# A change to a kernel

A Trainium2 kernel in Tile for eight cores. Each change is traced through the code before it is run; then its result is given, and at the end why.

## The inputs

From the reference program:

~~~python
kernel_name = 'mk_sandwich_d1_jaxref_r4_3895c6'
_drawn_inputs = setup_float32
def setup_float32(seed: int=0):
    np.random.seed(seed)
    _w = jnp.asarray
    def _L0_attn_setup():
        import jax, jax.numpy as jnp
        import numpy as np
        import math
        B, S, D = (4, 512, 256)
        H = 16
        HD = D // H
        DL = 64
        LAMBDA_DECAY = 0.01
        key = jax.random.key(0)
        ks = jax.random.split(key, 8)
        sc = lambda fan_in: 1.0 / math.sqrt(fan_in)
        return {'x': jax.random.normal(ks[0], (B, S, D), dtype=jnp.float32), 'W_q': jax.random.normal(ks[1], (D, D), dtype=jnp.float32) * sc(D), 'W_k': jax.random.normal(ks[2], (D, D), dtype=jnp.float32) * sc(D), 'W_v': jax.random.normal(ks[3], (D, D), dtype=jnp.float32) * sc(D), 'W_o': jax.random.normal(ks[4], (D, D), dtype=jnp.float32) * sc(D), 'W_down_kv': jax.random.normal(ks[5], (D, DL), dtype=jnp.float32) * sc(D), 'W_up_k': jax.random.normal(ks[6], (DL, D), dtype=jnp.float32) * sc(DL), 'W_up_v': jax.random.normal(ks[7], (DL, D), dtype=jnp.float32) * sc(DL)}
    _L0_attn_in = _L0_attn_setup()
    def _L0_ffn_setup():
        import jax, jax.numpy as jnp
        import numpy as np
        HIDDEN = 256
        N_ROUTED = 16
        N_SHARED = 2
        TOP_K = 2
        MID_R = HIDDEN // 4
        MID_S = HIDDEN // 2
        key = jax.random.key(0)
        ks = jax.random.split(key, 8)
        s = 0.02
        return {'x': jax.random.normal(ks[0], (2, 256, HIDDEN), dtype=jnp.float32), 'router_w': jax.random.normal(ks[1], (HIDDEN, N_ROUTED), dtype=jnp.float32) * s, 'wg_r': jax.random.normal(ks[2], (N_ROUTED, HIDDEN, MID_R), dtype=jnp.float32) * s, 'wu_r': jax.random.normal(ks[3], (N_ROUTED, HIDDEN, MID_R), dtype=jnp.float32) * s, 'wd_r': jax.random.normal(ks[4], (N_ROUTED, MID_R, HIDDEN), dtype=jnp.float32) * s, 'wg_s': jax.random.normal(ks[5], (N_SHARED, HIDDEN, MID_S), dtype=jnp.float32) * s, 'wu_s': jax.random.normal(ks[6], (N_SHARED, HIDDEN, MID_S), dtype=jnp.float32) * s, 'wd_s': jax.random.normal(ks[7], (N_SHARED, MID_S, HIDDEN), dtype=jnp.float32) * s}
    _L0_ffn_in = _L0_ffn_setup()
    _d = {'L0_attn_x': _L0_attn_in['x'], 'L0_attn_W_q': _L0_attn_in['W_q'], 'L0_attn_W_k': _L0_attn_in['W_k'], 'L0_attn_W_v': _L0_attn_in['W_v'], 'L0_attn_W_o': _L0_attn_in['W_o'], 'L0_attn_W_down_kv': _L0_attn_in['W_down_kv'], 'L0_attn_W_up_k': _L0_attn_in['W_up_k'], 'L0_attn_W_up_v': _L0_attn_in['W_up_v'], 'L0_ffn_router_w': _L0_ffn_in['router_w'], 'L0_ffn_wg_r': _L0_ffn_in['wg_r'], 'L0_ffn_wu_r': _L0_ffn_in['wu_r'], 'L0_ffn_wd_r': _L0_ffn_in['wd_r'], 'L0_ffn_wg_s': _L0_ffn_in['wg_s'], 'L0_ffn_wu_s': _L0_ffn_in['wu_s'], 'L0_ffn_wd_s': _L0_ffn_in['wd_s']}
    _x0 = _d['L0_attn_x']
    _d['L0_attn_x'] = jax.random.normal(jax.random.fold_in(jax.random.key(0), 1), (2, 2048, 256), dtype=_x0.dtype)
    del _x0
    return _d
def setup_float32(seed=0):
    import zlib
    import numpy as np
    out = dict(_drawn_inputs(seed))
    spreads = {}
    factors = {}
    for name, (base, spread) in spreads.items():
        noise = np.random.default_rng([zlib.crc32(name.encode()), seed]).standard_normal(out[name].shape)
        drawn = base * np.exp(spread * noise) if base else spread * noise
        out[name] = jnp.asarray(drawn.astype(out[name].dtype))
    for name, factor in factors.items():
        out[name] = (out[name] * factor).astype(out[name].dtype)
    return out
def setup_inputs():
    return {k: jnp.asarray(v).astype(jnp.bfloat16) for k, v in setup_float32(0).items()}
~~~

## The kernel

This version passes the check below. Parts that the changes do not touch are left out, as marked.

~~~python
import math
from contextlib import ExitStack
import ml_dtypes
import numpy as np
import concourse.bass as bass
from concourse import mybir
F32 = mybir.dt.float32
BF = mybir.dt.bfloat16
I32 = mybir.dt.int32
I16 = mybir.dt.int16
U32 = mybir.dt.uint32
ALU = mybir.AluOpType
ACTF = mybir.ActivationFunctionType
AX = mybir.AxisListType
# ... lines 15 to 19 left out
def _tables():
    t = np.zeros((4, 128, 12), np.float32)
    lq = math.log(1.0 / 16.0)
    for c in range(4):
        for p in range(128):
# ... lines 25 to 28 left out
            for r in (1, 2, 3):
                if c + r < 4:
                    row.append(0.0 if before else math.exp(-LAM * (512 * r - 511)))
                else:
                    row.append(math.exp(-LAM * (512 * (4 - r) - 511)) if before else 0.0)
            t[c, p, : len(row)] = row
    return t
def kernel(tc, ins, outs):
    nc = tc.nc
    np_bf = ml_dtypes.bfloat16
    x = ins["L0_attn_x"]
    out = outs[0]
    tab_d = nc.inline_tensor(_tables(), name="facs")
    ident_d = nc.inline_tensor(np.eye(128).astype(np_bf), name="ident_bf")
    identf_d = nc.inline_tensor(np.eye(128).astype(np.float32), name="ident_f32")
    jj, ii = np.meshgrid(np.arange(128), np.arange(128), indexing="ij")
    dm_d = nc.inline_tensor(np.exp(-2 * LAM * np.maximum(jj - ii, 0)).astype(np.float32), name="dmat")
    sel = np.zeros((16, 8, 128), np.float32)
    for m in range(8):
        sel[2 * m, m, :64] = 1
        sel[2 * m + 1, m, 64:] = 1
    sel_d = nc.inline_tensor(sel.reshape(16, 1024).astype(np_bf), name="selmat")
    blk = np.kron(np.eye(8), np.ones((16, 16))).astype(np.float32)
    blk_d = nc.inline_tensor(blk, name="blockmask")
# ... lines 53 to 59 stand in the diff
            work[0] += int(np.prod(o.shape[1:])) * k / 128 * m / 128
            nc.tensor.matmul(o, lhsT=lhsT, rhs=rhs, **kw)
        def tr(o, i, idt):
            work[0] += int(np.prod(o.shape[1:])) * i.shape[0] / 128
            nc.tensor.transpose(o, i, idt)
        def W(shape, dt, name):
            return wp.tile(shape, dt, name=name)
        xs = [W([128, 4, 256], BF, f"x{r}") for r in range(4)]
        pid = nc.sync.partition_id()
        def load_x(r):
            nc.sync.dma_start(
                out=xs[r][:],
                in_=x[0, bass.ds(((pid + r) % 4) * 512, 512), :].rearrange("(a p) d -> p a d", p=128),
            )
# ... lines 74 to 79 left out
        ident = W([128, 128], BF, "ident")
        identf = W([128, 128], F32, "identf")
# ... lines 82 to 86 left out
        nc.scalar.dma_start(out=ident[:], in_=ident_d[:, :])
# ... lines 88 to 98 left out
        wo = W([128, 2, 256], BF, "wo")
        rw = W([128, 2, 16], BF, "rw")
        wg = W([128, 2, 1280], BF, "wg")
        wu = W([128, 2, 1280], BF, "wu")
        wdn = W([128, 10, 256], BF, "wdn")
        selt = W([16, 1024], BF, "selt")
        nc.sync.dma_start(out=identf[:], in_=identf_d[:, :])
        nc.sync.dma_start(out=wo[:], in_=ins["L0_attn_W_o"][:, :].rearrange("(k p) n -> p k n", p=128))
        nc.sync.dma_start(out=rw[:], in_=ins["L0_ffn_router_w"][:, :].rearrange("(k p) e -> p k e", p=128))
        for dst, r_, s_ in ((wg, "L0_ffn_wg_r", "L0_ffn_wg_s"), (wu, "L0_ffn_wu_r", "L0_ffn_wu_s")):
# ... lines 109 to 117 left out
        nc.sync.dma_start(
            out=wdn[:, 0:8, :],
            in_=ins["L0_ffn_wd_r"][:, :, :].rearrange("e m d -> (e m) d").rearrange("(t p) d -> p t d", p=128),
        )
        nc.sync.dma_start(out=wdn[:, 8:10, :], in_=ins["L0_ffn_wd_s"][:, :, :].rearrange("n p d -> p n d"))
# ... lines 123 to 125 left out
        es.enter_context(
# ... lines 127 to 150 left out
        def banks(pool):
            def get(dt=F32):
                return pool.tile([128, 512 if dt == F32 else 1024], dt, name="w", tag="w")[:]
            return get
        def dup(ap):
            p = ap.shape[0]
            n = ap.shape[1] // 16
            return ap.rearrange("p (h d) -> p h d", d=16).unsqueeze(2).to_broadcast([p, n, 2, 16])
        def stats(blocks, name):
            n = len(blocks)
            st = sb.tile([128, n, 6], F32, name=name + "st", tag=f"st{n}", bufs=4)
            mv = sb.tile([128, n, 2], F32, name=name + "mv", tag=f"mv{n}", bufs=8)
            for i in range(n):
                nc.vector.bn_stats(st[:, i, :], blocks[i])
            for i in range(n):
                nc.vector.bn_aggr(mv[:, i, :], st[:, i, :])
            ve = sb.tile([128, n], F32, name=name + "ve", tag=f"ve{n}", bufs=4)
            nc.vector.tensor_scalar(ve[:], mv[:, :, 1], EPS, None, op0=ALU.add)
            rs = sb.tile([128, n], F32, name=name + "rs", tag=f"rs{n}", bufs=8)
            nc.gpsimd.tensor_tensor(rs[:], ve[:], mhalf[:, 0:n], op=ALU.pow)
            return mv, rs
        xns = [W([128, 4, 256], BF, f"xn{r}") for r in range(4)]
        xnT = [W([128, 2, 512], BF, f"xnT{r}") for r in range(4)]
# ... lines 174 to 176 left out
        def x_norm(r, a, eng):
            mv, rs = xst[r, a // 2]
            i = a % 2
            eng.tensor_scalar(
                xns[r][:, a, :], xs[r][:, a, :], mv[:, i, 0:1], rs[:, i : i + 1], op0=ALU.subtract, op1=ALU.mult
            )
        def x_trans(r, half, bk, copy):
            p = bk(BF)
            for k in range(2):
                for i in range(2):
                    a = 2 * half + i
                    tr(
                        p[:, k * 256 + i * 128 : k * 256 + i * 128 + 128], xns[r][:, a, k * 128 : (k + 1) * 128], ident[:]
                    )
            copy(
# ... lines 192 to 197 stand in the diff
        def proj(p, w, r, g, c0, c1):
            for k in range(2):
                mm(
                    p[:, 0 : c1 - c0],
                    lhsT=w[:, k, g * 128 : (g + 1) * 128],
                    rhs=xnT[r][:, k, c0:c1],
                    start=k == 0,
                    stop=k == 1,
                )
        def k_out(dst, p, c0, c1, col):
            nc.vector.scalar_tensor_tensor(
                dst, p, tab[:, col : col + 1], fack[:, c0:c1], op0=ALU.mult, op1=ALU.mult
            )
# ... lines 211 to 231 stand in the diff
                facq[:, c].unsqueeze(1).to_broadcast([128, 2, 256]),
                op=ALU.mult,
            )
        def prep_v(r, half, bk, copy):
            p = bk()
            for a in range(4):
                for k in range(2):
                    mm(
                        p[:, a * 128 : (a + 1) * 128],
                        lhsT=xnT[r][:, k, a * 128 : (a + 1) * 128],
                        rhs=wcv[:, k, half * 128 : half * 128 + 128],
# ... lines 243 to 248 stand in the diff
            )
        units = [
            [(a, g) for g in (0, 1) for a in (0, 1)],
            [(a, g) for g in (2, 3) for a in (0, 1)],
            [(2, g) for g in range(4)],
            [(3, g) for g in range(4)],
        ]
        order = []
        for u, pairs in enumerate(units):
            if u < 2:
                order += [(a, g, r, h) for r in range(4) for a, g in pairs for h in range(4)]
            else:
                order += [(a, g, r, h) for a, g in pairs for r in range(4) for h in range(4)]
        slot = {ag: (u, i) for u, pairs in enumerate(units) for i, ag in enumerate(pairs)}
        tiles = []
        while order:
            n = 3 - len(tiles) % 2
            tiles.append(order[:n])
            order = order[n:]
        accs = {}
        def qk(ps, t, ti):
            n = 3 - ti % 2
            s = ps.tile([128, n, 512], F32, name="s", tag=f"s{n}")
            pt = pp.tile([128, n, 512], BF, name="p", tag=f"p{n}")
            for kk in range(4):
                for i, (a, g, r, h) in enumerate(t):
# ... lines 275 to 280 left out
                    mm(
                        s[:, i, cols], lhsT=kt, rhs=qs[rows, g, a * 128 : (a + 1) * 128], start=True, stop=True
                    )
            own = [i for i, (a, g, r, h) in enumerate(t) if r == 0]
            while own:
                n = sum(1 for i in own if t[i][0] == t[own[0]][0])
                a, i = t[own[0]][0], own[0]
                v = s[:, i : i + n, a * 128 : (a + 1) * 128]
                nc.vector.tensor_tensor(v, v, dm[:].to_broadcast([128, n, 128]), op=ALU.mult)
                own = own[n:]
            nc.scalar.activation(pt[:, 0 : len(t), :], s[:, 0 : len(t), :], ACTF.Exp)
            return pt
        ready = {}
        def keep_warm(acc):
            for h in range(4):
                mm(
                    acc[32 * h : 32 * h + 32, :],
                    lhsT=zero[:, 0:32],
                    rhs=wck[:, 0, :],
                    start=False,
                    stop=False,
# ... lines 302 to 310 stand in the diff
                while n > 0 or credit[0] < -256:
                    keep_warm(accs[max(accs)])
                    credit[0] += work[0]
                    work[0] = 0
                    n -= 1
            flushed[0] = False
        ready = {}
        left = {u: 16 for u in range(4)}
        flushed = [False]
        def pv(t, pt, pool):
            for i, b in enumerate(t):
                a, g, r, h = b
                ready.setdefault((a, g, r), {})[h] = pt[:, i, :]
                if len(ready[a, g, r]) < 4:
                    continue
                u, c = slot[a, g]
                if u not in accs:
                    accs[u] = pool.tile([128, 512], F32, name="acc", tag="acc")
                    mm(accs[u][:], lhsT=zero[:], rhs=wck[:, 0, :], start=True, stop=False, skip_group_check=True)
                for kk in range(4):
                    for hh, p in ready[a, g, r].items():
                        mm(
# ... lines 333 to 339 left out
                del ready[a, g, r]
# ... lines 341 to 343 left out
                elif left[u] == 0:
                    flushed[0] = True
                    yield u, units[u]
        osb = [W([128, 256], BF, f"o_{a}") for a in range(4)]
        oexact = W([128, 4, 256], BF, "oexact")
        unsafe = W([128, 1], I32, "unsafe")
        def merge(a, c0, c1):
            nc.vector.copy_predicated(
                osb[a][:, c0:c1], unsafe[:].to_broadcast([128, c1 - c0]), oexact[:, a, c0:c1]
# ... lines 353 to 355 left out
        ones = W([128, 128], F32, "ones")
        def bound(hf, bk):
            gram = sb.tile([128, 2, 128], BF, name="gram", tag="gram")
            z = sb.tile([128, 1], F32, name="z", tag="z")
            p = bk()
            for j, w in enumerate((wq, wckc)):
                for k in range(2):
                    c = w[:, k, hf * 128 : (hf + 1) * 128]
                    mm(p[:, j * 128 : (j + 1) * 128], lhsT=c, rhs=c, start=k == 0, stop=k == 1)
            nc.vector.tensor_tensor(
                gram[:],
                p[:, 0:256].rearrange("p (j n) -> p j n", j=2),
                blk[:].unsqueeze(1).to_broadcast([128, 2, 128]),
                op=ALU.mult,
            )
            yield
            p = bk()
            for j in range(2):
                mm(p[:, j * 128 : (j + 1) * 128], lhsT=gram[:, j, :], rhs=gram[:, 1 - j, :], start=True, stop=True)
            t = sb.tile([128, 2, 128], F32, name="gg", tag="gg")
            nc.vector.tensor_copy(t[:, 0, :], p[:, 0:128])
            nc.vector.scalar_tensor_tensor(
                t[:, 1, :], t[:, 0, :], 1.0, p[:, 128:256], op0=ALU.mult, op1=ALU.mult, accum_out=z[:]
            )
            yield
# ... lines 381 to 386 stand in the diff
            mm(p[:, 0:2], lhsT=ones[:], rhs=safe[:], start=True, stop=True)
            cnt = W([128, 1], F32, "cnt")
            nc.vector.reduce_sum(cnt[:], p[:, 0:2], axis=AX.X)
            nc.vector.tensor_scalar(unsafe[:], cnt[:], 255.5, None, op0=ALU.is_lt)
        def exact(ps):
            after = W([128, 4, 512], I16, "every_2")
            dmT = W([128, 128], F32, "dmT")
            p = ps.tile([128, 512], F32, name="m0", tag="m0")
            nc.tensor.transpose(p[:, 0:128], dm[:, 0, :], identf[:])
            nc.vector.tensor_copy(dmT[:], p[:, 0:128])
            nc.vector.memset(km[:, :, 0:128], 0.0)
            for a in range(4):
                nc.vector.tensor_scalar(after[:, a, :], io512[:], 128.0 * a + 127.5, None, op0=ALU.is_gt)
            hmask = W([128, 4], F32, "hmask")
            for h in range(4):
                nc.vector.reduce_max(hmask[:, h : h + 1], identf[:, 32 * h : 32 * h + 32], axis=AX.X)
            P = W([128, 2048], BF, "every_0")
            PT = W([128, 16, 128], BF, "every_1")
            mx = W([128, 4], F32, "mxex")
            def head(a, g, h):
                q = sb.tile([128, 128], BF, name="qex", tag="qex")
                nc.vector.tensor_scalar(
# ... lines 409 to 412 left out
                    op0=ALU.mult,
                )
                s3 = ps.tile([128, 3, 512], F32, name="s", tag="s3")
                s2 = ps.tile([128, 2, 512], F32, name="s", tag="s2")
                for i, w in enumerate((kp, km)):
# ... lines 418 to 427 left out
                nc.vector.tensor_tensor(diag, diag, dmT[:], op=ALU.mult)
                nc.vector.reduce_max(mx[:, 0:1], own, axis=AX.X)
                nc.vector.reduce_max(mx[:, 1:2], s3[:].rearrange("p r n -> p (r n)"), axis=AX.X)
                nc.vector.tensor_scalar(mx[:, 0:1], mx[:, 0:1], mx[:, 1:2], -1.0, op0=ALU.max, op1=ALU.mult)
                nc.scalar.activation(P[:, 0:512], own, ACTF.Exp, bias=mx[:, 0:1])
                nc.scalar.activation(P[:, 512:2048], s3[:].rearrange("p r n -> p (r n)"), ACTF.Exp, bias=mx[:, 0:1])
                for i in range(2):
                    p = ps.tile([128, 1024], BF, name=f"m{i}", tag=f"m{i}")
                    for j in range(8):
                        b = 8 * i + j
                        nc.tensor.transpose(p[:, j * 128 : (j + 1) * 128], P[:, b * 128 : (b + 1) * 128], ident[:])
                    nc.vector.tensor_copy(PT[:, 8 * i : 8 * i + 8, :].rearrange("p j n -> p (j n)"), p[:])
                o = s2[:, 1, 0:32]
                for b in range(16):
                    v = vs[:, b, bass.ds(g * 4 + h, 1), :].rearrange("p o d -> p (o d)")
                    nc.tensor.matmul(o, lhsT=PT[:, b, :], rhs=v, start=b == 0, stop=b == 15)
                nc.vector.reciprocal(mx[:, 2:3], o[:, 16:17])
                nc.vector.tensor_scalar(
                    oexact[:, bass.ds(a, 1), bass.ds(g * 64 + h * 16, 16)].rearrange("p o d -> p (o d)"),
                    o[:, 0:16],
                    mx[:, 2:3],
                    None,
                    op0=ALU.mult,
                )
            with tc.For_i(0, 4) as a:
# ... lines 453 to 468 stand in the diff
            by = {}
            for i, (a, g) in enumerate(pairs):
                by.setdefault(a, []).append((i, g))
            for a, l in by.items():
                st = l[1][0] - l[0][0] if len(l) > 1 else 1
                m = len(l)
                i0, g0 = l[0]
                vv = p[:, 0:512].rearrange("p (c h d) -> p c h d", h=4, d=32)[:, i0 : i0 + st * (m - 1) + 1 : st, :, 0:16]
                rr = rc[:].rearrange("p (c h) -> p c h", h=4)[:, i0 : i0 + st * (m - 1) + 1 : st, :]
                nc.vector.tensor_tensor(
                    osb[a][:, g0 * 64 : (g0 + m) * 64].rearrange("p (c h d) -> p c h d", h=4, d=16),
                    vv,
                    rr.unsqueeze(3).to_broadcast([128, m, 4, 16]),
                    op=ALU.mult,
# ... lines 483 to 529 stand in the diff
                nc.vector.tensor_scalar(x2[:], xnb[a][:], mv[:, 0, 0:1], rs[:, 0:1], op0=ALU.subtract, op1=ALU.mult)
# ... lines 531 to 578 stand in the diff
            def silu2(gp, th):
                w = gp.shape[1]
                t1 = sb.tile([128, 512], BF, name="t1", tag="t1")
                nc.vector.scalar_tensor_tensor(t1[:, 0:w], th[:, 0:w], 1.0, gp, op0=ALU.add, op1=ALU.mult)
                return t1
# ... lines 584 to 618 stand in the diff
            for j in range(2):
                nc.vector.tensor_scalar(
                    cb[:, j, :], io16, idf[:, j : j + 1], wt[:, j : j + 1], op0=ALU.is_equal, op1=ALU.mult
# ... lines 622 to 642 stand in the diff
                    mm(
                        cp[:, i * 128 : (i + 1) * 128],
                        lhsT=selt[:, (m + i) * 128 : (m + i + 1) * 128],
                        rhs=combT[:, :],
                        start=True,
# ... lines 648 to 672 stand in the diff
            def finish(mv2, rs2):
                t0 = T([128, 256], F32, "t0")
                nc.vector.scalar_tensor_tensor(t0[:], y, rs2[:, 0:1], x1s[:], op0=ALU.mult, op1=ALU.add)
                nb = T([128, 1], F32, "nb")
                nc.vector.scalar_tensor_tensor(
                    nb[:], mv2[:, 0, 0:1], rs2[:, 0:1], mvs1[a][:], op0=ALU.mult, op1=ALU.add
                )
                fin = T([128, 256], BF, "fin")
                nc.vector.tensor_scalar(fin[:], t0[:], nb[:, 0:1], None, op0=ALU.subtract)
                every = T([128, 8, 256], BF, "every")
                with tc.collective(replica_groups=[list(range(8))], shared_outs=[every[:]], sems=1) as cc:
                    (recv,) = cc.sems
                    cc.remote_dma_broadcast_einops(every[:], fin[:], remote_sem=recv, repeat="R p f -> S p R f")
                    cc.wait_inc(recv, 16, acquire=[every[:]])
# ... lines 687 to 693 stand in the diff
            S.activation(warm[:], mhalf[:], ACTF.Exp)
            pj = bk()
            def warmup(n):
                for _ in range(n):
# ... lines 698 to 703 stand in the diff
            p = bk()
            for dt_ in range(2):
                for k in range(2):
                    o = p[:, dt_ * 256 + k * 128 : dt_ * 256 + (k + 1) * 128]
                    mm(o, lhsT=wk[:, k, dt_ * 128 : (dt_ + 1) * 128], rhs=ident[:], start=True, stop=False)
                    mm(o, lhsT=wv[:, k, dt_ * 128 : (dt_ + 1) * 128], rhs=ident[:], start=False, stop=True)
            S.copy(wkvT[:].rearrange("p a b -> p (a b)"), p)
            S.activation(fack[:], io512[:], ACTF.Exp, bias=tab[:, 3:4], scale=tab[:, 2:3])
            x_stats(0, 0)
            x_stats(0, 1)
            wcT = W([64, 256], BF, "wcT")
            warmup(2)
            p = bk()
            for dt_ in range(2):
                mm(p[0:64, 0:256], lhsT=wd[:, dt_, :], rhs=wkvT[:, dt_, :], start=dt_ == 0, stop=dt_ == 1)
            S.copy(wcT[:], p[0:64, 0:256])
            S.activation(facq[:], io512[:], ACTF.Exp, bias=tab[:, 1:2], scale=tab[:, 0:1])
            warmup(2)
            pw0, pw1, pwv = bk(), bk(), bk()
            mm(pw0, lhsT=wcT[:, 0:128], rhs=dup(wuk[:]), start=True, stop=True)
            mm(pw1, lhsT=wcT[:, 128:256], rhs=dup(wuk[:]), start=True, stop=True)
            S.copy(wck[:, 0, :], pw0)
            for a in range(4):
                x_norm(0, a, V)
            wq_dup(0)
            x_trans(0, 0, bk, S.copy)
            S.copy(wck[:, 1, :], pw1)
            x_trans(0, 1, bk, V.tensor_copy)
            for k in range(2):
                mm(
                    pwv[:, k * 256 : (k + 1) * 256], lhsT=wcT[:, k * 128 : (k + 1) * 128], rhs=wuv[:], start=True, stop=True
                )
# ... lines 736 to 743 stand in the diff
            S.copy(wcv[:].rearrange("p k n -> p (k n)"), pwv)
# ... lines 745 to 786 stand in the diff
                x_stats(r, half)
                for a in range(2):
# ... lines 789 to 852 stand in the diff
            while late:
                late.pop(0)()
~~~

## The check

Each version is built for the chip and then run in the instruction-level simulator with its race detector on. The run must end, and the outputs must be finite and agree with the reference within bounds. A version can fail by a data race, a semaphore race, a deadlock, NaN or inf, wrong values, a read of memory that it has not written, or a refusal by the build. The simulator fills memory that was never written with NaN and refuses most reads of bytes that still belong to an earlier tile. Tile gives a tile its slot at its first write; tiles of one tag take their slots in the order in which the code first writes them, while other ready work may be reordered; a deadlock over slots is found when the kernel is built.

## Change 1, to the kernel above

~~~diff
--- before.py
+++ after.py
@@ -53,7 +53,7 @@
     with ExitStack() as es:
         wp = es.enter_context(tc.sbuf_pool(name="wp", bufs=1))
         sb = es.enter_context(tc.sbuf_pool(name="sb", bufs=2))
-        pp = es.enter_context(tc.sbuf_pool(name="pp", bufs=4))
+        pp = es.enter_context(tc.sbuf_pool(name="pp", bufs=5))
         work = [0.0]
         def mm(o, lhsT, rhs, **kw):
             k, m = lhsT.shape[0], lhsT.free_size() if hasattr(lhsT, "free_size") else int(np.prod(lhsT.shape[1:]))
@@ -192,6 +192,13 @@
                 xnT[r][:, :, half * 256 : half * 256 + 256],
                 p[:, 0:512].rearrange("p (k n) -> p k n", k=2),
             )
+        def prep_x(r, bk):
+            p = bk(BF)
+            for k in range(2):
+                for a in range(4):
+                    tr(p[:, k * 512 + a * 128 : k * 512 + a * 128 + 128], xns[r][:, a, k * 128 : (k + 1) * 128], ident[:])
+            yield
+            nc.vector.tensor_copy(xnT[r][:].rearrange("p k n -> p (k n)"), p)
         wck = W([128, 2, 512], BF, "wck")
         wcv = W([128, 2, 256], BF, "wcv")
         wqd = W([128, 2, 512], BF, "wqd")
@@ -211,21 +218,25 @@
         def prep_k0(g, bk):
             p = bk()
             proj(p, wck, 0, g, 0, 512)
+            yield
             k_out(kp[:, g, 0:256], p[:, 0:256], 0, 256, 4)
             k_out(km[:, g, 128:512], p[:, 128:512], 128, 512, 5)
         def prep_k0_rest(g, bk):
             p = bk()
             proj(p, wck, 0, g, 256, 512)
+            yield
             k_out(kp[:, g, 256:512], p[:, 0:256], 256, 512, 4)
         def prep_k(r, g, bk):
             p = bk()
             proj(p, wck, r, g, 0, 512)
+            yield
             k_out(ko[:, g, r - 1, :], p, 0, 512, 5 + r)
         def prep_q(g0, half, bk):
             p = bk()
             c = slice(half * 256, half * 256 + 256)
             for g in range(2):
                 proj(p[:, g * 256 : (g + 1) * 256], wqd, 0, g0 + g, c.start, c.stop)
+            yield
             nc.vector.tensor_tensor(
                 qs[:, g0 : g0 + 2, c],
                 p.rearrange("p (g n) -> p g n", g=2),
@@ -243,6 +254,7 @@
                         start=k == 0,
                         stop=k == 1,
                     )
+            yield
             copy(
                 vs[:, 4 * r : 4 * r + 4, 8 * half : 8 * half + 8, 0:16],
                 p.rearrange("p (a h d) -> p a h d", a=4, d=16),
@@ -302,9 +314,9 @@
                     skip_group_check=True,
                 )
         credit = [0.0]
-        boost = {2: 2, 3: 2, 28: 2, 29: 2, 51: 3, 52: 2, 55: 3, 59: 2, 64: 3, 70: 3, 76: 3, 81: 3, 85: 2, 92: 3, 97: 3}
+        boost = {2: 2, 3: 2, 28: 2, 30: 2, 52: 2, 54: 2}
         def pace(ti):
-            credit[0] = min(credit[0] + work[0] - 1400, 600)
+            credit[0] = min(credit[0] + work[0] - 1300, 1300)
             work[0] = 0
             if accs and not flushed[0]:
                 n = boost.get(ti, 0)
@@ -381,6 +393,7 @@
             p = bk()
             mm(p[:, 0:1], lhsT=blk[:], rhs=z[:], start=True, stop=True)
             nc.vector.tensor_scalar(safe[:, hf : hf + 1], p[:, 0:1], (LIMIT / 16) ** 4, None, op0=ALU.is_le)
+            del p
             yield
         def verdict(bk):
             p = bk()
@@ -453,16 +466,15 @@
                 with tc.For_i(0, 4) as g:
                     with tc.For_i(0, 4) as h:
                         head(a, g, h)
-        def norm(u, pairs, bk, alone):
+        def norm(u, pairs, bk):
             c0, n = slot[pairs[0]][1], len(pairs)
             t = sb.tile([128, 512], F32, name="u", tag="u", bufs=5)
             nc.vector.tensor_copy(t[:, 0 : n * 128], accs[u][:, c0 * 128 : (c0 + n) * 128])
-            yield
-            yield
+            yield "p"
             p = bk()
             for i in range(n):
                 tr(p[:, i * 128 : (i + 1) * 128], t[:, i * 128 : (i + 1) * 128], identf[:])
-            yield
+            yield "v"
             v = p[:, 0 : n * 128].rearrange("p (h d) -> p h d", d=32)
             rc = sb.tile([128, 16], F32, name="rc", tag="rc")
             nc.vector.reciprocal(rc[:, 0 : 4 * n], v[:, :, 16])
@@ -483,47 +495,42 @@
                 )
                 if u:
                     merge(a, 0 if u == 1 else g0 * 64, (g0 + m) * 64)
-            yield
-            if alone:
-                yield
         xnb, x2Ts, es_, mvs1 = {}, {}, {}, {}
         late = []
         def front(blocks, bk):
             def T(a, shape, dt, name):
                 return W(shape, dt, f"{name}_{a}")
-            def turn_(src):
+            n = len(blocks)
+            def turn_(srcs):
                 p = bk(BF)
+                for i, src in enumerate(srcs):
+                    for k in range(2):
+                        c = i * 256 + k * 128
+                        tr(p[:, c : c + 128], src[:, k * 128 : (k + 1) * 128], ident[:])
+                return p
+            yield "p"
+            p = turn_([osb[a] for a in blocks])
+            yield "v"
+            oT = sb.tile([128, 2, 256], BF, name="oT", tag="oT")
+            nc.vector.tensor_copy(oT[:, 0:n, :].rearrange("p a n -> p (a n)"), p[:, 0 : n * 256])
+            del p
+            yield "p"
+            yb = bk()
+            ys = [yb[:, i * 256 : (i + 1) * 256] for i in range(n)]
+            for i in range(n):
                 for k in range(2):
-                    tr(p[:, k * 128 : (k + 1) * 128], src[:, k * 128 : (k + 1) * 128], ident[:])
-                return p
-            ps_ = [turn_(osb[a]) for a in blocks]
-            yield
-            oTs = []
-            for a, p in zip(blocks, ps_):
-                oT = T(a, [128, 2, 128], BF, "oT")
-                nc.vector.tensor_copy(oT[:].rearrange("p k n -> p (k n)"), p[:, 0:256])
-                oTs.append(oT)
-            del ps_, p
-            yield
-            ys = []
-            for oT in oTs:
-                y = bk()[:, 0:256]
-                for k in range(2):
-                    mm(y, lhsT=oT[:, k, :], rhs=wo[:, k, :], start=k == 0, stop=k == 1)
-                ys.append(y)
-            yield
+                    mm(ys[i], lhsT=oT[:, i, k * 128 : (k + 1) * 128], rhs=wo[:, k, :], start=k == 0, stop=k == 1)
+            yield "v"
             m1 = [stats([y], "y") for y in ys]
-            yield
-            yield
+            yield "v"
             zs = []
             for a, y, (mv1, rs1) in zip(blocks, ys, m1):
                 x1s = T(a, [128, 256], F32, "x1s")
                 nc.vector.scalar_tensor_tensor(x1s[:], y, rs1[:, 0:1], xs[0][:, a, :], op0=ALU.mult, op1=ALU.add)
                 zs.append(stats([x1s[:]], "z"))
                 xnb[a] = x1s
-            del ys, y
-            yield
-            yield
+            del ys, y, yb
+            yield "v"
             x2s = []
             for a, (mv, rs), (mv1, rs1) in zip(blocks, zs, m1):
                 x2 = T(a, [128, 256], BF, "x2")
@@ -531,48 +538,49 @@
                 x2s.append(x2)
                 mvs1[a] = T(a, [128, 1], F32, "m1")
                 nc.vector.tensor_tensor(mvs1[a][:], mv1[:, 0, 0:1], rs1[:, 0:1], op=ALU.mult)
-            yield
-            ps_ = [turn_(x2) for x2 in x2s]
-            yield
-            for a, p in zip(blocks, ps_):
-                x2Ts[a] = T(a, [128, 2, 128], BF, "x2T")
-                nc.vector.tensor_copy(x2Ts[a][:].rearrange("p k n -> p (k n)"), p[:, 0:256])
-            del ps_, p
-            yield
-            lps = []
-            for a in blocks:
-                lp = bk()[:, 0:16]
+            yield "p"
+            p = turn_(x2s)
+            yield "v"
+            x2T = sb.tile([128, 4, 128], BF, name="x2T", tag="x2T")
+            nc.vector.tensor_copy(x2T[:, 0 : 2 * n, :].rearrange("p a n -> p (a n)"), p[:, 0 : n * 256])
+            for i, a in enumerate(blocks):
+                x2Ts[a] = x2T[:, 2 * i : 2 * i + 2, :]
+            del p
+            yield "p"
+            lp = bk()
+            for i, a in enumerate(blocks):
                 for k in range(2):
-                    mm(lp, lhsT=x2Ts[a][:, k, :], rhs=rw[:, k, :], start=k == 0, stop=k == 1)
-                lps.append(lp)
-            yield
-            for a, lp in zip(blocks, lps):
-                mx = T(a, [128, 1], F32, "mx")
-                nc.vector.reduce_max(mx[:], lp, axis=AX.X)
-                e = T(a, [128, 16], F32, "e")
-                nc.vector.tensor_scalar(e[:], lp, mx[:, 0:1], None, op0=ALU.subtract)
-                nc.scalar.activation(e[:], e[:], ACTF.Exp)
-                es_[a] = e
-            del lps, lp
-            yield
+                    mm(
+                        lp[:, i * 16 : i * 16 + 16], lhsT=x2Ts[a][:, k, :], rhs=rw[:, k, :], start=k == 0, stop=k == 1
+                    )
+            yield "v"
+            mx = sb.tile([128, 2], F32, name="mx", tag="mx")
+            e = sb.tile([128, 2, 16], F32, name="e", tag="e")
+            l3 = lp[:, 0 : n * 16].rearrange("p (a e) -> p a e", e=16)
+            nc.vector.reduce_max(mx[:, 0:n], l3, axis=AX.X)
+            nc.vector.tensor_tensor(
+                e[:, 0:n, :], l3, mx[:, 0:n].unsqueeze(2).to_broadcast([128, n, 16]), op=ALU.subtract
+            )
+            nc.scalar.activation(e[:, 0:n, :], e[:, 0:n, :], ACTF.Exp)
+            for i, a in enumerate(blocks):
+                es_[a] = e[:, i, :]
+            del lp, l3
         def ffn(a, bk):
             def T(shape, dt, name):
                 return W(shape, dt, f"{name}_{a}")
-            x1s, x2T, e = xnb[a], x2Ts[a], es_[a]
-            def mid(w, m, cnt):
-                p = bk()
+            def mid(p, c, w, m, cnt):
                 for i in range(cnt):
                     for k in range(2):
                         mm(
-                            p[:, i * 128 : (i + 1) * 128],
+                            p[:, c + i * 128 : c + (i + 1) * 128],
                             lhsT=w[:, k, (m + i) * 128 : (m + i + 1) * 128],
-                            rhs=x2T[:, k, :],
+                            rhs=x2Ts[a][:, k, :],
                             start=k == 0,
                             stop=k == 1,
                         )
-                return p
-            def gate(m, cnt):
-                gp = mid(wg, m, cnt)[:, 0 : cnt * 128]
+                return p[:, c : c + cnt * 128]
+            def gate(p, m, cnt):
+                gp = mid(p, 0, wg, m, cnt)
                 th = sb.tile([128, 512], F32, name="th", tag="th")
                 nc.scalar.activation(th[:, 0 : cnt * 128], gp, ACTF.Tanh, scale=0.5)
                 return gp, th
@@ -584,35 +592,36 @@
             hT = T([128, 10, 128], BF, "hT")
             def hv(m, cnt):
                 return hT[:, m : m + cnt, :].rearrange("p a n -> p (a n)")
-            g0 = gate(0, 4)
-            yield
+            yield "p"
+            x1s, e = xnb[a], es_[a]
+            g0 = gate(bk(), 0, 4)
+            u0 = mid(bk(), 0, wu, 0, 4)
+            yield "v"
+            t1 = silu2(*g0)
+            t20 = sb.tile([128, 512], BF, name="t20", tag="t20")
+            nc.vector.tensor_tensor(t20[:], t1[:], u0, op=ALU.mult)
+            del g0, u0
+            yield "v"
             top = T([128, 8], F32, "top")
             idx = T([128, 8], U32, "idx")
             sm = T([128, 1], F32, "sm")
             den = T([128, 1], F32, "den")
             idf = T([128, 2], F32, "idf")
             wt = T([128, 2], F32, "wt")
-            nc.vector.max_with_indices(top[:], idx[:], e[:])
-            nc.vector.reduce_sum(sm[:], e[:], axis=AX.X)
+            nc.vector.max_with_indices(top[:], idx[:], e)
+            nc.vector.reduce_sum(sm[:], e, axis=AX.X)
             nc.vector.reduce_sum(den[:], top[:, 0:2], axis=AX.X)
             nc.vector.tensor_copy(idf[:], idx[:, 0:2])
             nc.vector.scalar_tensor_tensor(den[:], sm[:], 1e-9, den[:], op0=ALU.mult, op1=ALU.add)
-            yield
-            u0 = mid(wu, 0, 4)
-            yield
-            t1 = silu2(*g0)
-            del g0
-            yield
-            g4 = gate(4, 4)
-            yield
-            t20 = sb.tile([128, 512], BF, name="t20", tag="t20")
-            nc.vector.tensor_tensor(t20[:], t1[:], u0, op=ALU.mult)
-            del u0
-            yield
-            u4 = mid(wu, 4, 4)
-            yield
+            yield "p"
+            g4 = gate(bk(), 4, 4)
+            u4 = mid(bk(), 0, wu, 4, 4)
+            yield "v"
             t1 = silu2(*g4)
-            del g4
+            t24 = sb.tile([128, 512], BF, name="t24", tag="t24")
+            nc.vector.tensor_tensor(t24[:], t1[:], u4, op=ALU.mult)
+            del g4, u4
+            yield "v"
             nc.vector.reciprocal(den[:], den[:])
             nc.vector.tensor_scalar(wt[:], top[:, 0:2], den[:, 0:1], 0.5, op0=ALU.mult, op1=ALU.mult)
             cb = T([128, 2, 16], F32, "cb")
@@ -622,21 +631,19 @@
                 )
             comb = T([128, 16], F32, "comb")
             nc.vector.tensor_tensor(comb[:], cb[:, 0, :], cb[:, 1, :], op=ALU.add)
-            yield
-            g8 = gate(8, 2)
-            yield
-            t24 = sb.tile([128, 512], BF, name="t24", tag="t24")
-            nc.vector.tensor_tensor(t24[:], t1[:], u4, op=ALU.mult)
-            del u4
-            yield
-            u8 = mid(wu, 8, 2)
-            tr(u8[0:16, 256:384], comb[:], identf[:])
-            yield
+            yield "p"
+            p = bk()
+            g8 = gate(p, 8, 2)
+            u8 = mid(p, 256, wu, 8, 2)
+            ct = bk()
+            tr(ct[0:16, 0:128], comb[:], identf[:])
+            yield "v"
             combT = T([16, 128], BF, "combT")
-            nc.vector.tensor_copy(combT[:], u8[0:16, 256:384])
+            nc.vector.tensor_copy(combT[:], ct[0:16, 0:128])
             t1 = silu2(*g8)
-            del g8
-            yield
+            nc.vector.scalar_tensor_tensor(hv(8, 2), t1[:, 0:256], 0.5, u8, op0=ALU.mult, op1=ALU.mult)
+            del p, ct, g8, u8
+            yield "p"
             def spread(m):
                 cp = bk()
                 for i in range(4):
@@ -648,25 +655,15 @@
                         stop=True,
                     )
                 return cp
-            c0 = spread(0)
-            yield
-            nc.vector.scalar_tensor_tensor(hv(8, 2), t1[:, 0:256], 0.5, u8[:, 0:256], op0=ALU.mult, op1=ALU.mult)
-            del u8
-            yield
-            c4 = spread(4)
-            yield
+            c0, c4 = spread(0), spread(4)
+            yield "v"
             nc.vector.tensor_tensor(hv(0, 4), t20[:], c0, op=ALU.mult)
-            del c0
-            yield
+            nc.vector.tensor_tensor(hv(4, 4), t24[:], c4, op=ALU.mult)
+            del c0, c4
+            yield "p"
             y = bk()[:, 0:256]
-            for j, m in enumerate((8, 9, 0, 1, 2, 3)):
-                mm(y, lhsT=hT[:, m, :], rhs=wdn[:, m, :], start=j == 0, stop=False)
-            yield
-            nc.vector.tensor_tensor(hv(4, 4), t24[:], c4, op=ALU.mult)
-            del c4
-            yield
-            for m in (4, 5, 6, 7):
-                mm(y, lhsT=hT[:, m, :], rhs=wdn[:, m, :], start=False, stop=m == 7)
+            for j, m in enumerate((8, 9, 0, 1, 2, 3, 4, 5, 6, 7)):
+                mm(y, lhsT=hT[:, m, :], rhs=wdn[:, m, :], start=j == 0, stop=m == 7)
             def last_stats():
                 st = stats([y], "y")
                 late.append(lambda: finish(*st))
@@ -687,7 +684,6 @@
                 o = out[:, :, :].rearrange("z s d -> (z s) d").rearrange("(r a p) d -> p r a d", r=8, p=128)
                 nc.sync.dma_start(out=o[:, :, a, :], in_=every[:])
             late.append(last_stats)
-            yield
         V, S, G = nc.vector, nc.scalar, nc.gpsimd
         with tc.psum_pool(name="pw", bufs=7) as pw:
             bk = banks(pw)
@@ -698,6 +694,9 @@
                     mm(
                         pj[:, 0:256], lhsT=wk[:, 0, 0:128], rhs=wv[:, 0, :], start=True, stop=True, skip_group_check=True
                     )
+            def run(g):
+                for _ in g:
+                    pass
             def wq_dup(k):
                 S.copy(wqd[:, k, :].rearrange("p (h t d) -> p h t d", t=2, d=16), dup(wq[:, k, :]))
             wkvT = W([128, 2, 256], BF, "wkvT")
@@ -736,8 +735,8 @@
             wq_dup(1)
             G.memset(vs[:, 0:4, :, 16:32], 1.0)
             x_stats(1, 0)
-            prep_k0(0, bk)
-            prep_q(0, 0, bk)
+            run(prep_k0(0, bk))
+            run(prep_q(0, 0, bk))
             for _ in range(3):
                 mm(pj, lhsT=zero[:], rhs=wck[:, 0, :], start=True, stop=True, skip_group_check=True)
             x_stats(1, 1)
@@ -745,42 +744,38 @@
         for a in range(4):
             x_norm(1, a, G)
         G.memset(vs[:, 4:8, :, 16:32], 1.0)
-        bg = []
-        def at(pos, f, *args):
-            bg.append((pos, lambda: f(*args)))
         def chain(*gs):
             for g_ in gs:
                 yield from g_
-        def one(pool, tag):
-            def get(dt=F32):
-                return pool.tile([128, 512 if dt == F32 else 1024], dt, name=tag, tag=tag)[:]
-            return get
-        gens = []
         pend = []
+        lane = []
+        new = []
         def drain():
             t, pt = pend.pop(0)
             for u, pairs in pv(t, pt, ps):
-                nrm = norm(u, pairs, mbank, u in (0, 3))
-                next(nrm)
-                new.append(nrm)
+                nrm = norm(u, pairs, mbank)
+                kind = next(nrm)
                 if u == 1:
-                    new.append(chain(front([0, 1], mbank), ffn(0, mbank), ffn(1, mbank)))
+                    nrm = chain(nrm, front([0, 1], mbank), ffn(0, mbank), ffn(1, mbank))
                 elif u == 2:
-                    new.append(chain(front([2], mbank), ffn(2, mbank)))
-        new = []
+                    nrm = chain(nrm, front([2], mbank), ffn(2, mbank))
+                new.append([nrm, kind])
+        def advance(kind):
+            if lane and lane[0][1] == kind:
+                lane[0][1] = next(lane[0][0], None)
+                if lane[0][1] is None:
+                    lane.pop(0)
         def step_v():
             if late:
                 late.pop(0)()
-            gens.extend(new)
+            lane.extend(new)
             new.clear()
-            step_t()
-        def step_t():
-            while gens and next(gens[0], 1) == 1:
-                gens.pop(0)
+            advance("v")
         turn = [0]
         def mbank(dt=F32):
             turn[0] ^= 1
-            return one(ps, f"m{turn[0]}")(dt)
+            tag = f"m{turn[0]}"
+            return ps.tile([128, 512 if dt == F32 else 1024], dt, name=tag, tag=tag)[:]
         bk = mbank
         with tc.psum_pool(name="ps", bufs=1, reuse_waits="tile") as ps:
             def x_half(r, half):
@@ -789,64 +784,72 @@
                     x_norm(r, 2 * half + a, G)
                 if half:
                     G.memset(vs[:, 4 * r : 4 * r + 4, :, 16:32], 1.0)
-            VC = V.tensor_copy
-            at(0, prep_k0, 1, bk)
-            at(1, prep_v, 0, 0, bk, VC)
-            for r in (1, 2, 3):
-                b = 6.4 * r
-                if r < 3:
-                    at(b - 5, x_half, r + 1, 0)
-                    at(b - 4, x_half, r + 1, 1)
-                at(b - 4.4, x_trans, r, 0, bk, VC)
-                at(b - 3.4, x_trans, r, 1, bk, VC)
-                at(b - 2.4, prep_k, r, 0, bk)
-                at(b - 1, prep_k, r, 1, bk)
-                at(b + 0.2, prep_v, r, 0, bk, VC)
-            at(18, prep_q, 2, 0, bk)
-            at(20, prep_k0, 2, bk)
-            at(22, prep_k0, 3, bk)
-            at(24, prep_v, 0, 1, bk, VC)
-            for r in (1, 2, 3):
-                b = 25.6 + 6.4 * r
-                at(b - 4.4, prep_k, r, 2, bk)
-                at(b - 2.4, prep_k, r, 3, bk)
-                at(b - 0.5, prep_v, r, 1, bk, VC)
-            for g in range(4):
-                at(42 + 2 * g, prep_k0_rest, g, bk)
-            for g in range(2):
-                at(43 + 2 * g, prep_q, 2 * g, 1, bk)
-            at(33, lambda: G.memset(oexact[:], 0.0))
-            at(33, lambda: G.memset(ones[:], 1.0))
-            at(
-                33,
-                lambda: G.tensor_copy(
+            def guard_setup():
+                G.memset(oexact[:], 0.0)
+                G.memset(ones[:], 1.0)
+                G.tensor_copy(
                     wckc[:].rearrange("p k (h d) -> p k h d", d=16),
                     wck[:].rearrange("p k (h t d) -> p k h t d", t=2, d=16)[:, :, :, 0, :],
-                ),
-            )
+                )
+            VC = V.tensor_copy
             b0, b1 = bound(0, bk), bound(1, bk)
-            for i, b in enumerate((b0, b1, b0, b1, b0, b1)):
-                at(34.5 + 1.6 * i, next, b)
-            at(45, verdict, bk)
-            bg.sort(key=lambda e: e[0])
+            prep = {
+                1: [prep_k0(1, bk), prep_v(0, 0, bk, VC)],
+                3: [prep_x(1, bk)],
+                5: [prep_k(1, 0, bk), prep_k(1, 1, bk)],
+                7: [prep_v(1, 0, bk, VC), prep_x(2, bk)],
+                9: [prep_k(2, 0, bk), prep_k(2, 1, bk)],
+                11: [prep_v(2, 0, bk, VC), prep_x(3, bk)],
+                13: [prep_k(3, 0, bk), prep_k(3, 1, bk)],
+                15: [prep_v(3, 0, bk, VC), prep_q(2, 0, bk)],
+                17: [prep_k0(2, bk), prep_k0(3, bk)],
+                19: [prep_v(0, 1, bk, VC), prep_k(1, 2, bk)],
+                21: [prep_k(1, 3, bk), prep_v(1, 1, bk, VC)],
+                23: [prep_k(2, 2, bk), prep_k(2, 3, bk)],
+                25: [prep_v(2, 1, bk, VC), prep_k0_rest(0, bk)],
+                27: [prep_k(3, 2, bk), prep_k(3, 3, bk)],
+                29: [prep_v(3, 1, bk, VC), prep_k0_rest(1, bk)],
+                31: [prep_k0_rest(2, bk), prep_k0_rest(3, bk)],
+                33: [prep_q(0, 1, bk), prep_q(2, 1, bk)],
+            }
+            guard = {37: b0, 39: b1, 41: b0, 43: b1, 45: b0, 47: b1}
+            halves = {1: (2, 0), 2: (2, 1), 6: (3, 0), 8: (3, 1)}
+            evict = []
             for ti, t in enumerate(tiles):
                 pend.append((t, qk(ps, t, ti)))
                 if ti == 50:
                     flag = nc.values_load(unsafe[0:1, 0:1], min_val=0, max_val=1)
                     with tc.If(flag == 1):
                         exact(ps)
-                while bg and bg[0][0] <= ti:
-                    bg.pop(0)[1]()
+                while evict:
+                    next(evict.pop(0), None)
+                if ti in halves:
+                    x_half(*halves[ti])
+                if ti == 31:
+                    guard_setup()
                 step_v()
-                if len(pend) > 2:
-                    drain()
-                step_t()
+                if ti % 2 == 0:
+                    while len(pend) > 2:
+                        drain()
+                elif ti in prep:
+                    for g_ in prep[ti]:
+                        next(g_)
+                        evict.append(g_)
+                    if ti == 5:
+                        while evict:
+                            next(evict.pop(0), None)
+                elif ti in guard:
+                    next(guard[ti])
+                elif ti == 49:
+                    verdict(bk)
+                else:
+                    advance("p")
                 pace(ti)
             while pend:
                 drain()
-            while gens or new or late:
+            while lane or new or late:
                 step_v()
-                step_t()
+                advance("p")
         with tc.psum_pool(name="pt", bufs=7, reuse_waits="tile") as ptail:
             for _ in chain(front([3], banks(ptail)), ffn(3, banks(ptail))):
                 pass
~~~

### Trace

**Step 1. Hunks in order.**
- `pp` goes from `bufs=4` to `bufs=5`, for tags `p3` and `p2`.
- `prep_x` is new: eight transposes into one bank, a yield, then one copy into `xnT[r]`.
- `prep_k0`, `prep_k0_rest`, `prep_k`, `prep_q` and `prep_v` become generators with a yield between matmuls and eviction.
- `boost`, credit and cap change. `bound` gains `del p`.
- `norm` and `front` yield kinds "p" and "v". `front` packs two blocks per bank; `oT`, `x2T`, `mx` and `e` move to `sb` tags with 2 slots.
- `ffn` takes two banks per "p" step. `g8` and `u8` share a bank, and `ct` takes its own.
- The position list becomes the `prep`, `guard`, `halves` and `evict` schedule. Drains happen on even `ti` only.

**Step 2. Bank sum.** Pool `ps`: `s3` 3, `s2` 2, `m0`, `m1` and `acc` one each, so 8 banks. This is unchanged.

**Step 3. Are keys written before `qk` reads them?** Tiles alternate 3 and 2 blocks, so 256 blocks give tiles 0 to 102.
- Unit 0 takes r outermost, 16 blocks per r, g=0 before g=1. Block 8 (r=0, g=1) is in tile 3; `prep_k0(1)` is projected at ti 1 and evicted at ti 2.
- Block 16 (r=1) is in tile 6 (blocks 15, 16, 17). `prep_k(1,0)` starts at ti 5, and `if ti == 5: while evict:` evicts it in the same trip. Its `xnT[1]` comes from `prep_x(1)` at 3, evicted at 4.
- Block 32 (r=2) is in tile 12; keys at 9, evicted at 10; `prep_x(2)` at 7, evicted at 8.
- Block 48 (r=3) is in tile 19; keys at 13, `prep_x(3)` at 11.
- Unit 1 begins at block 64, tile 25: `prep_q(2,0)` at 15 and `prep_k0(2)`, `(3)` at 17. Its r=1 is tile 32, keys from 19 and 21; later r from 23 and 27.
- Unit 2 begins at block 128, tile 51. `kp` columns 256:512 are done by 32 and both second-half q by 34.

The normalised inputs exist too: `halves` gives r=2 at 1 and 2, r=3 at 6 and 8. Every reader follows its writer.

**Step 4. Values against `pv`.** At even `ti`, `while len(pend) > 2` drains tiles ti-3 and ti-2. The first full group (blocks 0 to 3) ends in tile 1, drained at 4; `prep_v(0,0)` is evicted at 2. For r=1, block 19 is in tile 7, drained at 10, against eviction at 8. For r=2, tile 14 is drained at 16, against 12. For r=3, tile 20 is drained at 22, against 16. Second half: block 67, tile 26, is drained at 28, against 20. At most four `pt` tiles are in `pend`, two per tag, and one drained tile can still be held through `ready`, so at most three per tag, under five slots.

**Step 5. `prep_x` layout.** Column `k*512 + a*128` of a 1024-element bf16 bank equals `xnT[r][:, k, a*128:]` flattened. The transposes have even unit-step runs and nothing accumulates, so the 2-byte transpose warning is not met.

**Step 6. Can a main-loop bank be reused while its holder still has reads to come?** Preps allocate at odd ti, and `evict` empties at the next even ti before anything else allocates. `norm` of unit 0 starts in the drain at 28, and 29 to 33 are prep trips, so its "p" falls at 35 and its "v" at 36. Guards at 37 to 47 write and read their bank within one `next`. `verdict` at 49 does the same.

Unit 1 ends at block 127, tile 50, drained at 52. Its chain: `norm` p 53, v 54; `front` p 55, v 56; `yb` p 57, stats v 58, last read v 59, v 60; p 61, v 62; `lp` p 63, v 64. `ffn(0)`: p 65, v 66, v and p 67, v 68, v and p 69, v 70, p 71, v 72, `y` p 73. `last_stats` runs at 74 and `finish` at 75, inside `step_v`, before `advance("p")` at 75. `ffn(1)` ends at 83, `finish` at 85, then `norm(2)` takes its bank.

**Step 7. The tail loop, where "p" runs on every trip.** `ffn(2)` takes p 97, 99 and 101, and its combT "v" at 102. Trip 1: `c0`, `c4`. Trip 2: both read, then `y` is allocated. Trip 3: `last_stats`, then `norm(3)` allocates while `finish` still has to read `y`. Do they collide? `turn[0] ^= 1` alternates and `norm` takes only one bank, so it gets the other tag. Trip 4: `finish` reads `y`, then the norm ends. No cycle arises.

**Step 8. `keep_warm` on a flushed accumulator.** At 52 `flushed` skips `pace`, then is reset. Unit 2's accumulator is first written in tile 52 (block 131), drained at 54. So `pace(53)` may add to `accs[1]`, already copied out by `norm`. It adds a product with `zero`, after the copy in code and before the next `acc` tile's first write. The same holds at 79. At 28 tiles 25 and 26 drain together and `accs[1]` exists. This touches only values that are no longer needed.

**Step 9. Packed groups.** In `yb`, group i=1's `start` clears the bank's bits after group 0 has stopped. The Trainium skill's PSUM page says `first_mm` clears bits, not data, so group 0's sum survives; the same applies to `lp` and to `g8`/`u8`. The tanh reads columns 0:256 while `u8` matmuls target 256:512 of the same bank: a collision if unordered. Both are one tile, and same-bank pairs of engines within a tensor are serialised.

**Step 10. Shapes and operands.** `l3` is [128,n,16], and the max over X gives [128,n], broadcast back. Each VectorE instruction has at most one PSUM tensor as input, for example `l3`, `u0`, `u4`, `u8`, `c0`, `c4`, `gp`. `es_[a]` is [128,16]. `x2Ts[a][:, k, :]` is [128,128], matching columns `i*256+k*128`.

**Step 11. Two-slot tags.** `e` and `x2T` from `front([0,1])` are last read in `ffn(1)`; `front([2])` takes slot two, and `front([3])` reuses slot one after `ffn(1)` in code. `oT` and `mx` die inside `front`. `t20` and `t24` are consumed before their third use.

**Step 12. Guard.** `guard_setup` at 31 precedes the `wckc` read at 37. `safe` is complete at 47, `unsafe` at 49, and the load is at 50, when no lane bank is held.

**Step 13. SBUF.** `pp` grows by 3072+2048 = 5120 bytes. `oT` and `x2T` stay at 2048 each. Several weights and facs tiles are in omitted lines, so the total cannot be formed. The printed and left-out tiles together look large, in the region of 200 KiB against about 208 usable, so this stays an open risk.

**Step 14. Weighing.** No ordering, slot or value fault was found. The riskiest new access is `finish` reading `y` in the tail after `norm(3)` allocates, closed by `turn[0] ^= 1`. Next is the key eviction at 5, closed by the `ti == 5` loop. The forecast is a pass, with a space refusal as the main alternative.

Verdict before the run: it passes the check (chance of passing: 80 in 100).

### Result

The version passed the check.

## Why change 1 passed

A near version deadlocked:

~~~text
concourse.bass_interp.DeadlockException: Deadlock detected!
Tile m1_1925 (needed by I-1844, BassTileConditionalBlock from kernel.py::821) is waiting for a slot of tag 'm1' (without tag= or offset=, a tile's tag is its name) of pool 'ps' (bufs=1); all of that tag's slots are held by m1_1806.
If the tiles on a line above must be live at the same time, raise bufs= for their tag or give some of them another tag.
Core 0, ins I-1954, InstReciprocal from kernel.py::479 deadlocked waiting for instruction I-1844, BassTileConditionalBlock from kernel.py::821 to start in instruction I-1954
[cut]
~~~

From that version to this one:

~~~diff
--- before.py
+++ after.py
@@ -394,4 +394,5 @@
             mm(p[:, 0:1], lhsT=blk[:], rhs=z[:], start=True, stop=True)
             nc.vector.tensor_scalar(safe[:, hf : hf + 1], p[:, 0:1], (LIMIT / 16) ** 4, None, op0=ALU.is_le)
+            del p
             yield
         def verdict(bk):
@@ -812,5 +813,5 @@
                 33: [prep_q(0, 1, bk), prep_q(2, 1, bk)],
             }
-            guard = {35: b0, 37: b1, 39: b0, 41: b1, 43: b0, 45: b1}
+            guard = {37: b0, 39: b1, 41: b0, 43: b1, 45: b0, 47: b1}
             halves = {1: (2, 0), 2: (2, 1), 6: (3, 0), 8: (3, 1)}
             evict = []
@@ -840,5 +841,5 @@
                 elif ti in guard:
                     next(guard[ti])
-                elif ti == 47:
+                elif ti == 49:
                     verdict(bk)
                 else:
~~~

The easiest place to break is the block `exact(ps)`, emitted at tile 50 right after `qk` and before `step_v()`. It writes `m0` and `m1`, each one slot (`bufs=1`), so no `m0` or `m1` bank may be open across it with reads still to come.

Unit 0's accumulator is drained at 28. Trips 29, 31 and 33 are in `prep`. With `guard = {37: b0, ...}`, trip 35 reaches `advance("p")`, the norm takes its bank, and its reads follow at 36. Guards 37 to 47 and the verdict at 49 allocate and read within one call. At 50 no `m0` or `m1` bank is open.

In the near version guards filled 35 to 45 and the verdict 47, so the first free odd trip was 49. The norm transposed into its bank there, and its `nc.vector.reciprocal` came in `step_v()` at 50, behind the block. The message shows this cycle: the block waits for a slot of `m1` held by `m1_1806`, and `InstReciprocal` waits for the block. The rule, one slot per tag held until its last reader, comes from the message and the code. The guard and verdict shifts together free trip 35. `del p` alone is not run; the message does not point at it.

On a chip. No chip run of this version is shown, and a pass in the simulator leaves that open.

The trace in hindsight. The forecast was right. Steps 6 and 12 decided it: norm "p" at 35 and "v" at 36, and "the load is at 50, when no lane bank is held"; recounted, both hold. The tile, drain and tail trip numbers of steps 3, 4, 6, 7 and 8 also recount correctly. Step 14 is false in "The riskiest new access is `finish` reading `y` in the tail": the near run shows it is the open norm bank across the block at 50, which step 12 closed in half a line. Step 13 rested on left-out tiles and a guess, "in the region of 200 KiB"; the build settles that the space suffices. The run also settles the slot doubts of steps 7 and 11 for the checker. Step 1 is slightly off in "`ffn` takes two banks per "p" step": the last one, which allocates `y`, takes a single bank; nothing rests on it.

To carry over. When work is rescheduled around a conditional block that writes one-slot PSUM tags, list each two-stage job and check that none has allocated a bank of one of those tags before the block with its reads only after it; moving an unrelated job by two trips can decide this.
